# A change to a kernel

A Trainium2 kernel in Tile. Each change is traced through the code before it is run; then its result is given, and at the end why.

## The inputs

From the reference program:

~~~python
kernel_name = 'mk_flamingo_gated_d4_seqx_r8_c6f1cf'
~~~

The reference program's inputs, by name, type and shape:

~~~text
x: float32 [4, 256, 128]
ctx_1024: float32 [4, 256, 128]
mask_BxSxS2_bk0: bool [4, 256, 256]
g_xattn: float32 [4]
g_ffn: float32 [4]
L0_xattn_Wq: float32 [128, 128]
L0_xattn_Wk: float32 [128, 128]
L0_xattn_Wv: float32 [128, 128]
L0_xattn_Wo: float32 [128, 128]
L0_ffn_W_Q: float32 [128, 128]
L0_ffn_W_K: float32 [128, 128]
L0_ffn_W_O: float32 [128, 128]
L0_ffn_W_inv: float32 [128, 128]
L0_ffn_V_fwd: float32 [8, 128, 64]
L0_ffn_W_fwd: float32 [8, 128, 64]
L0_ffn_U_fwd: float32 [8, 128, 64]
L0_ffn_b_fwd: float32 [8, 128]
L0_ffn_V_inv: float32 [8, 128, 64]
L0_ffn_W_inv_exp: float32 [8, 128, 64]
L0_ffn_U_inv: float32 [8, 128, 64]
L0_ffn_b_inv: float32 [8, 128]
L0_ffn_router_w1: float32 [128, 128]
L0_ffn_router_b1: float32 [128]
L0_ffn_router_w2: float32 [8, 128]
L0_ffn_router_b2: float32 [8]
L0_ffn_alpha_bi: float32 []
L0_ffn_expert_bias: float32 [8]
L1_xattn_Wq: float32 [1024, 128]
L1_xattn_Wkv: float32 [2048, 128]
L1_xattn_Wo: float32 [128, 1024]
L1_xattn_nbias: float32 [1]
L1_ffn_centroids: float32 [8, 128]
L1_ffn_gamma: float32 [8, 128]
L1_ffn_beta: float32 [8, 128]
L1_ffn_W1: float32 [8, 512, 128]
L1_ffn_b1: float32 [8, 512]
L1_ffn_W2: float32 [8, 128, 512]
L1_ffn_b2: float32 [8, 128]
L2_ffn_kernel: float32 [128, 128]
L2_ffn_bias: float32 [128]
L2_ffn_a: float32 [128, 16]
L2_ffn_b: float32 [16, 128]
L3_xattn_ln_l_w: float32 [128]
L3_xattn_ln_l_b: float32 [128]
L3_xattn_ln_c_w: float32 [128]
L3_xattn_ln_c_b: float32 [128]
L3_xattn_Wq: float32 [128, 1024]
L3_xattn_Wkv: float32 [128, 2048]
L3_xattn_Wo: float32 [1024, 128]
L3_xattn_bo: float32 [128]
L3_ffn_gate_w: float32 [8, 128]
L3_ffn_gate_k: float32 [8, 128, 512]
L3_ffn_up_k: float32 [8, 128, 512]
L3_ffn_down_k: float32 [8, 512, 128]
L3_ffn_sh_gate: float32 [128, 256]
L3_ffn_sh_up: float32 [128, 256]
L3_ffn_sh_down: float32 [256, 128]
~~~

## The kernel

This version passes the check below. Parts that the changes do not touch are left out, as marked.

~~~python
import math
from contextlib import ExitStack
import numpy as np
import concourse.bass as bass
import concourse.tile as tile
from concourse import bass_isa, mybir
from concourse._compat import with_exitstack
from concourse.masks import make_identity
F32 = mybir.dt.float32
U8 = mybir.dt.uint8
I32 = mybir.dt.int32
AF = mybir.ActivationFunctionType
ALU = mybir.AluOpType
AX = mybir.AxisListType
P = 128
B, S, D = 4, 256, 128
T = S // P
G = 2
GT = G * T
GN = G * S
H = 16
E = 8
EPS = 1e-5
SCALE8 = 1.0 / math.sqrt(8.0)
FEATS, PAIRS, VALUES = 20, 7, 5
BLOCK = P
LATER = 40.0
ROUND = 12582912.0
@with_exitstack
def flamingo_kernel(ctx: ExitStack, tc: tile.TileContext, a: dict, out: bass.AP):
    nc = tc.nc
    const = ctx.enter_context(tc.tile_pool(name="const", bufs=1))
    wts = ctx.enter_context(tc.tile_pool(name="wts", bufs=1))
    work = ctx.enter_context(tc.tile_pool(name="work", bufs=2))
    small = ctx.enter_context(tc.tile_pool(name="small", bufs=4))
    dram = ctx.enter_context(tc.tile_pool(name="dram", bufs=2, space=bass.MemoryType.DRAM))
    psum = ctx.enter_context(tc.tile_pool(name="psum", bufs=2, space=bass.MemoryType.PSUM))
    def ps_mm(shape, name):
        return psum.tile(shape, F32, tag="mm", name=name, bufs=6)
    def ps_sum(shape, g, name):
        return psum.tile(shape, F32, tag=f"sum{g}", name=name, bufs=1)
    def ps_pair(name):
        return [ps_mm([P, 512], f"{name}_{i}") for i in range(2)]
    def feat(name):
        return work.tile([P, GN], F32, tag="feat", name=name, bufs=FEATS)
    def feat2(name):
        return feat(name).rearrange("p (c q) -> p c q", c=2)
    def pair(shape, name):
        return work.tile(shape, F32, tag="pr", name=name, bufs=PAIRS)
    def tokens(name):
        return work.tile([P, S], F32, tag="s1k", name=name, bufs=4)
# ... lines 52 to 63 left out
    def load(name, shape, src, tag=None):
# ... lines 65 to 73 left out
    def load_wide(i, src, down=False):
# ... lines 75 to 83 left out
    early = wts.tile([P, 7, D], F32, tag="small", name="early", bufs=1)
# ... lines 85 to 91 left out
    f0 = {n: load_early(2 + i, n) for i, n in enumerate(("L0f_WQT", "L0f_WKT", "L0f_WinvT", "L0f_WOT", "L0f_w1T"))}
# ... lines 93 to 105 left out
    ctx_tm = load("ctx_tm", [P, B, T, D], a["ctx"].rearrange("b (t p) d -> p b t d", p=P))
# ... lines 107 to 112 left out
    centT = load("centT", [P, E], a["L1f_centT"])
# ... lines 114 to 119 left out
    lnlw = load("lnlw", [P, 1], a["L3x_ln_l_w"])
    lnlb = load("lnlb", [P, 1], a["L3x_ln_l_b"])
    lncw = load("lncw", [P, 1], a["L3x_ln_c_w"])
    lncb = load("lncb", [P, 1], a["L3x_ln_c_b"])
    bo3 = load("bo3", [1, D], a["L3x_bo"])
    gwT = load("gwT", [P, E], a["L3f_gate_wT"])
    ident = const.tile([P, P], F32, name="ident")
# ... lines 127 to 157 left out
    nc.gpsimd.memset(neghalf, -0.5)
# ... lines 159 to 165 stand in the diff
    row8 = tokens("row8")[:, 0:P].rearrange("p (j e) -> p j e", j=4)
# ... lines 167 to 172 left out
        t = work.tile([P, T, H, 32], F32, tag="va", name=f"va_{name}", bufs=VALUES)
# ... lines 174 to 176 left out
    tg = const.tile([P, 8], F32, name="tg")
# ... lines 178 to 185 left out
    nc.vector.tensor_reduce(wmax, wk2, AX.X, ALU.max, apply_absolute_value=True)
# ... lines 187 to 192 left out
    wq2 = const.tile([P, D], F32, name="wq2")
# ... lines 194 to 223 stand in the diff
        o = feat(name)
        evac(o, pp)
        return o
    def attention8(batches, start, finish, layer):
        rows = [slice(32 * j, 32 * j + 32) for j in range(4)]
# ... lines 229 to 239 stand in the diff
                    for j, r in enumerate(rows):
                        nc.tensor.matmul(
                            self.sc[j][:, qt, :],
                            lhsT=self.qp[c // 2][r, c % 2, qt * P : (qt + 1) * P],
                            rhs=self.kp[c // 2][r, c % 2, :],
                            start=True,
                            stop=True,
# ... lines 247 to 258 stand in the diff
                nc.vector.tensor_tensor(self.qm[c // 2][:, c % 2, :], pm, self.qp[c // 2][:, c % 2, :], ALU.add)
            def weights(self, c):
                st = [ps_mm([P, T, S], f"st_{self.name}_{c}_{j}") for j in range(4)]
# ... lines 262 to 271 left out
                for n in range(2):
                    pw = pair([P, 2, T, S], f"pw_{self.name}_{c}_{n}")
                    for i in range(2):
                        nc.scalar.activation(pw[:, i], st[2 * n + i], AF.Exp, scale=SCALE8)
                    out.append(pw)
                return out
            def values(self, c, pw):
                if c % 2 == 0:
                    self.po = ps_sum([P, 2, S], self.b // G, f"po_{self.name}_{c}")
                for kt in range(T):
                    for j, r in enumerate(rows):
                        nc.tensor.matmul(
                            self.po[r, c % 2, :],
                            lhsT=self.va[:, kt, 4 * c + j, :],
                            rhs=pw[j // 2][:, j % 2, kt, :],
                            start=(kt == 0),
                            stop=(kt == T - 1),
                        )
# ... lines 290 to 296 stand in the diff
                    pf = ps_mm([P, H, 32], f"pfo_{self.name}_{t}")
# ... lines 298 to 303 left out
                    nc.vector.reciprocal(rs[:, t, :], pf[:, :, 8])
# ... lines 305 to 346 stand in the diff
            for ci in range(2):
                c = 2 * cp + ci
# ... lines 349 to 352 left out
        def project(self, cp):
            self.qh[cp] = self.wide(self.wq, self.qT, cp, "qh")
            self.kh[cp] = self.wide(self.wkv, self.srcT, cp, "kh")
        def project_values(self, n):
            va = self.va[n] = work.tile([P, T, 8, 64], F32, tag="va", name=f"va_{self.name}_{n}", bufs=VALUES)
# ... lines 358 to 367 left out
        def scores(self, c):
# ... lines 369 to 378 left out
                    )
# ... lines 380 to 397 stand in the diff
                        ps[32 * k : 32 * k + 32, :],
                        lhsT=tri[:, P : P + 32],
                        rhs=pr[k // 2][:, k % 2, kt * S : (kt + 1) * S],
# ... lines 401 to 408 stand in the diff
            else:
                nc.vector.tensor_scalar(rs, ps, self.eps, None, ALU.add)
                nc.vector.reciprocal(rs, rs)
        def divide(self, cp):
            pb = ps_mm([P, 2, S], f"pb_{self.name}_{cp}")
            for ci in range(2):
                nc.tensor.matmul(pb[:, ci, :], lhsT=sel64[:, ci, :], rhs=self.rs[cp], start=True, stop=True)
            nc.vector.tensor_tensor(self.oT[cp], self.oT[cp], pb, ALU.mult)
        def output(self):
            pf = ps_mm([P, T, D], f"pf_{self.name}")
            for t in range(T):
                if self.bias is not None:
                    nc.tensor.matmul(pf[:, t, :], lhsT=ones, rhs=self.bias, start=True, stop=False)
                for c in range(8):
                    nc.tensor.matmul(
# ... lines 424 to 426 left out
                        start=(c == 0 and self.bias is None),
                        stop=(c == 7),
# ... lines 429 to 472 stand in the diff
        nc.vector.tensor_tensor(o, o, idx8, ALU.mult)
        first = small.tile([P, GT], F32, tag="first", name=f"first_{name}")
# ... lines 475 to 477 left out
    def softmax8(lg, n, name):
        m = small.tile([P, n], F32, tag="smm", name=f"smm_{name}")
# ... lines 480 to 485 stand in the diff
        nc.vector.tensor_tensor(lg, lg, s.unsqueeze(2).to_broadcast([P, n, E]), ALU.mult)
# ... lines 487 to 489 left out
    for layer, k in ((1, 1), (3, 2)):
        for g in range(B // G):
            t = dram.tile([blocks(k) * BLOCK, D], F32, tag=f"rows{layer}", name=f"rows_f{layer}_{g}")
            zeroed = nc.sync.dma_start(
                out=t.rearrange("(j p) d -> p j d", p=P), in_=zero.unsqueeze(1).to_broadcast([P, blocks(k), D])
# ... lines 495 to 502 stand in the diff
            self.xs = {}
            hot = hots[0]
            if len(hots) == 2:
                hot = small.tile([P, GT, E], F32, tag="hot12", name=f"hot_{name}", bufs=2)
# ... lines 507 to 509 left out
            for i in range(2):
                nc.tensor.matmul(
                    pc[:, i].rearrange("p t e -> p (t e)"),
                    lhsT=tri[:, i * P : (i + 1) * P],
                    rhs=hf,
# ... lines 515 to 520 stand in the diff
                nc.vector.tensor_tensor(cum[:, t + 1, :], pc[:, 1, t, :], cum[:, t, :], ALU.add)
            blk = small.tile([P, E], F32, tag="blk", name=f"blk_{name}", bufs=2)
# ... lines 523 to 528 stand in the diff
            nc.vector.tensor_reduce(first, bb, AX.X, ALU.add)
            nc.vector.scalar_tensor_tensor(blk, blk, float(BLOCK), first, ALU.mult, ALU.add)
# ... lines 531 to 534 left out
            for i, h in enumerate(hots):
                at = small.tile([P, GT, E], F32, tag="at", name=f"at_{name}_{i}", bufs=2)
                nc.vector.tensor_tensor(at, base, h, ALU.mult)
                sf = small.tile([P, GT], F32, tag="sf", name=f"sf_{name}_{i}", bufs=2)
                nc.vector.tensor_reduce(sf, at, AX.X, ALU.add)
                si = small.tile([P, GT], I32, tag="si", name=f"si_{name}_{i}", bufs=4)
# ... lines 541 to 546 stand in the diff
            )
            es = small.tile([1, 16], F32, tag="es", name=f"es_{name}", bufs=2)
# ... lines 549 to 554 stand in the diff
                    slots_of[self.name][0],
                    bass.IndirectOffsetOnAxis(ap=self.slots[i][:, t : t + 1], axis=0),
# ... lines 557 to 571 left out
        def fetch(self, j):
            k = min(self.n, j + 4)
            t = self.xs[j // 4] = feat(f"xs_{self.name}_{j}").rearrange("p (j d) -> p j d", j=4)
            read = nc.sync.dma_start(out=t[:, 0 : k - j, :], in_=self.rv[:, j:k, :])
            for w in self.writes:
                self.need(read, w)
        def expert(self, j, engines):
            return nc.values_load(
                self.experts[0:1, j : j + 1],
                engines=engines,
                min_val=0,
                max_val=E - 1,
                skip_runtime_bounds_check_because="a count of ones that was held to E - 1",
            )
        def run(self, width, weights, down_weights, turn, up, cost):
            name, n = self.name, self.n
# ... lines 588 to 610 stand in the diff
                        py, lhsT=h[:, f, :], rhs=wd[:, f * P : (f + 1) * P], start=(f == 0), stop=(f == 3)
                    )
                if j % 4 == 0:
                    ys[0] = feat(f"ys_{name}_{j}").rearrange("p (j d) -> p j d", j=4)
# ... lines 615 to 634 stand in the diff
                for t in range(GT):
# ... lines 636 to 640 left out
    def start0(b):
        cb = ctxT[:, b * S : (b + 1) * S]
        qp, kp = [feat2(f"qp0_{b}_{n}") for n in range(2)], [feat2(f"kp0_{b}_{n}") for n in range(2)]
        va = values8(f"a0_{b}")
        xT = tokens(f"xT0_{b}")
        def keys(n):
            pt = ps_mm([P, 2, S], f"pk0_{b}_{n}")
            for ci in range(2):
                nc.tensor.matmul(pt[:, ci, :], lhsT=wk0[:, 2 * n + ci, :], rhs=cb, start=True, stop=True)
            nc.scalar.activation(kp[n], pt, AF.Identity, bias=ones8)
        def queries(n):
            pt = ps_mm([P, 2, S], f"pq0_{b}_{n}")
            for ci in range(2):
                nc.tensor.matmul(pt[:, ci, :], lhsT=wq0[:, 2 * n + ci, :], rhs=xT, start=True, stop=True)
            nc.scalar.copy(qp[n], pt)
        def values():
            pv = ps_mm([P, T, H, 8], f"pv0_{b}")
            for t in range(T):
                nc.tensor.matmul(
                    pv[:, t].rearrange("p h e -> p (h e)"),
                    lhsT=cb[:, t * P : (t + 1) * P],
                    rhs=wv0,
                    start=True,
# ... lines 664 to 709 stand in the diff
            plg.rearrange("p r t e -> p (r t) e"),
# ... lines 711 to 719 stand in the diff
            for t in range(GT):
# ... lines 721 to 724 left out
            evac(w_, pw)
            wT.append(w_)
# ... lines 727 to 733 stand in the diff
                nc.sync.dma_start(
# ... lines 735 to 737 left out
        def products(n, wb):
# ... lines 739 to 742 left out
            pr = feat(f"f0pr_{g}_{n}")
# ... lines 744 to 748 left out
        po = ps_sum([P, GN], g, f"f0po_{g}")
# ... lines 750 to 753 left out
        behind = []
        for n in range(8):
            if n + 2 < 8:
                wbs.append(spread(n + 2))
            behind.append((n, products(n, wbs.pop(0))))
# ... lines 759 to 775 stand in the diff
            pr = pair([P, 2, 512], f"pr_{name}")
            for jj in range(2):
                nc.vector.scalar_tensor_tensor(pr[:, jj, :], sc[jj], 0.125, neg, ALU.mult, ALU.add)
# ... lines 779 to 809 stand in the diff
        for t in range(GT):
# ... lines 811 to 822 stand in the diff
            nc.vector.tensor_scalar(xT, pt, st[:, 516:517], st[:, 517:518], ALU.mult, ALU.add)
        def up(st, xT, name):
# ... lines 825 to 828 left out
            for f in range(4):
                bf = st[:, 512 + f : 513 + f]
                if f < 2:
                    nc.scalar.activation(h[:, f, :], pp[:, f, :], AF.Relu, bias=bf)
                else:
# ... lines 834 to 845 stand in the diff
        xpad = pair([P, T, 4, 4, 32], f"xpad_{b}")
        def keys(n):
            nc.gpsimd.dma_start(out=kp[n], in_=a["L2x_ctxT"][:, b, 2 * n : 2 * n + 2, :])
            nc.scalar.activation(kp[n], kp[n], AF.Identity, bias=ones8)
        def queries(n):
            pt = ps_mm([P, 2, S], f"pq2_{b}_{n}")
            for ci in range(2):
                for t in range(T):
                    nc.tensor.transpose(
                        pt[:, ci, t * P : (t + 1) * P], xpad[:, t, 2 * n + ci].rearrange("p j e -> p (j e)"), ident
                    )
# ... lines 857 to 882 stand in the diff
            nc.vector.tensor_scalar(pr[:, jj, :], sc[jj], 88.0, -88.0, ALU.min, ALU.max)
        nc.scalar.activation(pr, pr, AF.Exp, scale=0.125)
        return pr
    def affine_transposed(src, w, bias, name, tag):
        pt = ps_mm([P, S], f"pt_{name}")
        for t in range(T):
# ... lines 889 to 928 stand in the diff
        nc.vector.tensor_tensor(dst, pp[1], sl, ALU.mult)
    def feed3(g):
        r, xT, weight = groups3[g]
        hs = [feat(f"f3hs_{g}_{f}") for f in range(2)]
        for f in range(2):
            fs = slice(f * P, (f + 1) * P)
            pp = ps_pair(f"pp_f3sh_{g}_{f}")
# ... lines 936 to 942 stand in the diff
                nc.tensor.matmul(
                    py[:, t, :], lhsT=hs[f][:, t * P : (t + 1) * P], rhs=shared["shd"][:, f, :], start=(f == 0), stop=(f == 1)
# ... lines 945 to 951 stand in the diff
# ... lines 952 to 976 left out
# ... lines 977 to 986 stand in the diff
            late = wts.tile([P, 7, D], F32, tag="small", name="late", bufs=1)
            shared["shg"] = late[:, 0:2, :].rearrange("p c d -> p (c d)")
            shared["shu"] = late[:, 2:4, :].rearrange("p c d -> p (c d)")
            shared["shd"] = late[:, 4:6, :]
# ... lines 991 to 1020 stand in the diff
# ... lines 1021 to 1109 left out
~~~

## The check

Each version is built for the chip and then run in the instruction-level simulator with its race detector on. The run must end, and the outputs must be finite and agree with the reference within bounds. A version can fail by a data race, a semaphore race, a deadlock, NaN or inf, wrong values, a read of memory that it has not written, or a refusal by the build. The simulator fills memory that was never written with NaN and refuses most reads of bytes that still belong to an earlier tile. Tile gives a tile its slot at its first write; tiles of one tag take their slots in the order in which the code first writes them, while other ready work may be reordered; a deadlock over slots is found when the kernel is built.

## Change 1, to the kernel above

~~~diff
--- before.py
+++ after.py
@@ -159,7 +159,7 @@
     ones = const.tile([1, P], F32, name="ones")
     nc.gpsimd.memset(ones, 1.0)
     nmx = []
-    for i in range(2):
+    for i in range(4):
         t = const.tile([P, T, 4, 32], F32, name=f"nmx{i}")
         nc.gpsimd.memset(t, 0.0)
         nmx.append(t)
@@ -194,30 +194,54 @@
     nc.vector.tensor_scalar(wq2, wk2, rscale, ROUND, ALU.mult, ALU.add)
     nc.vector.tensor_scalar(wq2, wq2, ROUND, 7.0, ALU.subtract, ALU.min)
     nc.vector.tensor_scalar(wq2, wq2, -8.0, wscale, ALU.max, ALU.mult)
+    streams, now = [], [0.0]
+    class Stream:
+        def __init__(self, steps, later=0.0):
+            self.steps, self.at, self.done = steps, now[0] + later, False
+            streams.append(self)
+    def run_streams():
+        while streams:
+            s = min(streams, key=lambda s: s.at)
+            now[0] = s.at
+            cost = next(s.steps, None)
+            if cost is None:
+                s.done = True
+                streams.remove(s)
+            else:
+                s.at += cost
+    def joined(*others):
+        while not all(s.done for s in others):
+            yield 0.5
+    HOP = 0.7
     def layernorm(src, dst, name):
-        st = small.tile([P, T, 6], F32, tag="bnst", name=f"st_{name}")
-        mv = small.tile([P, T, 2], F32, tag="bnmv", name=f"mv_{name}")
-        for t in range(T):
+        n = src.shape[1]
+        st = small.tile([P, n, 6], F32, tag="bnst", name=f"st_{name}")
+        mv = small.tile([P, n, 2], F32, tag="bnmv", name=f"mv_{name}")
+        for t in range(n):
             nc.vector.bn_stats(st[:, t, :], src[:, t, :])
+        for t in range(n):
             nc.vector.bn_aggr(mv[:, t, :], st[:, t, :])
-        ve = small.tile([P, T], F32, tag="bnve", name=f"ve_{name}")
+        ve = small.tile([P, n], F32, tag="bnve", name=f"ve_{name}")
         nc.gpsimd.tensor_scalar(ve, mv[:, :, 1], EPS, None, ALU.add)
-        rs = small.tile([P, T], F32, tag="bnrs", name=f"rs_{name}")
+        rs = small.tile([P, n], F32, tag="bnrs", name=f"rs_{name}")
         nc.gpsimd.tensor_tensor(rs, ve, neghalf, ALU.pow)
-        for t in range(T):
+        yield 2.2
+        for t in range(n):
             o, i = dst(t), src[:, t, :]
             if len(o.shape) > 2:
                 i = i.rearrange("p (c j e) -> p c j e", c=4, j=4)
             nc.vector.tensor_scalar(o, i, mv[:, t, 0:1], rs[:, t : t + 1], ALU.subtract, ALU.mult)
+        yield HOP
     def normed(src, name, tag="ln"):
         o = work.tile([P, T, D], F32, tag=tag, name=name, bufs=4 if tag == "fe" else 2)
-        layernorm(src, lambda t: o[:, t, :], name)
+        yield from layernorm(src, lambda t: o[:, t, :], name)
         return o
     def transposed(dst, src, name):
         pt = ps_mm([P, S], f"pt_{name}")
         for t in range(T):
             nc.tensor.transpose(pt[:, t * P : (t + 1) * P], src[:, t, :], ident)
         evac(dst, pt)
+        yield HOP
     def project(w, src, name):
         pp = ps_mm([P, GN], f"pp_{name}")
         nc.tensor.matmul(pp, lhsT=w, rhs=src, start=True, stop=True)
@@ -229,11 +253,10 @@
         class Batch:
             def __init__(self, b):
                 self.b, self.name = b, f"a{layer}_{b}"
-                self.qp, self.kp, self.va, self.pieces = start(b)
+                self.qp, self.kp, self.va, steps = start(b)
+                self.begun = Stream(steps)
                 self.oT, self.qm = {}, {}
-            def begin(self, n):
-                for _ in range(min(n, len(self.pieces))):
-                    self.pieces.pop(0)()
+                self.nmx = nmx[2 * (b % 2) : 2 * (b % 2) + 2]
             def scores(self, c):
                 self.sc = [ps_mm([P, T, S], f"sc_{self.name}_{c}_{j}") for j in range(4)]
                 for qt in range(T):
@@ -247,12 +270,12 @@
                         )
             def maxima(self, c):
                 for j in range(4):
-                    nc.vector.tensor_reduce(nmx[c % 2][:, :, j, 8], self.sc[j], AX.X, ALU.max, negate=True)
+                    nc.vector.tensor_reduce(self.nmx[c % 2][:, :, j, 8], self.sc[j], AX.X, ALU.max, negate=True)
             def less_max(self, c):
                 pm = ps_mm([P, S], f"pm_{self.name}_{c}")
                 for t in range(T):
                     nc.tensor.transpose(
-                        pm[:, t * P : (t + 1) * P], nmx[c % 2][:, t].rearrange("p j e -> p (j e)"), ident
+                        pm[:, t * P : (t + 1) * P], self.nmx[c % 2][:, t].rearrange("p j e -> p (j e)"), ident
                     )
                 if c % 2 == 0:
                     self.qm[c // 2] = feat2(f"qm_{self.name}_{c}")
@@ -290,7 +313,8 @@
                 if c % 2 == 1:
                     self.oT[c // 2] = feat2(f"oTp_{self.name}_{c}")
                     nc.scalar.copy(self.oT[c // 2], self.po)
-            def divided(self):
+            def finished(self):
+                yield HOP
                 o = tokens(f"o_{self.name}").rearrange("p (t h e) -> p t h e", t=T, h=H)
                 rs = small.tile([P, T, H], F32, tag="rs", name=f"rs_{self.name}")
                 for t in range(T):
@@ -305,42 +329,40 @@
                     nc.vector.tensor_tensor(
                         o[:, t], pf[:, :, 0:8], rs[:, t, :].unsqueeze(2).to_broadcast([P, H, 8]), ALU.mult
                     )
-                return o.rearrange("p t h e -> p t (h e)")
-        def after(a, c, pw):
-            a.values(c, pw)
-            if c == 3:
-                finish(a.b, a.divided())
-        a = Batch(batches[0])
-        for _ in range(len(a.pieces)):
-            a.begin(1)
-            yield 0.6
+                yield 1.3
+                yield from finish(self.b, o.rearrange("p t h e -> p t (h e)"))
+        a, following, behind, ends = Batch(batches[0]), None, None, []
+        yield from joined(a.begun)
         a.scores(0)
         a.maxima(0)
-        yield 3.0
-        behind, following = None, None
+        yield 2.0
         for n in range(4 * len(batches)):
             c, last = n % 4, n // 4 + 1 == len(batches)
-            if c == 1 and not last:
+            if c == 0 and not last:
                 following = Batch(batches[n // 4 + 1])
-            if following:
-                following.begin(2)
+            if c == 3 and not last:
+                yield from joined(following.begun)
             ahead = a if c < 3 else following
             a.less_max(c)
             if ahead:
                 ahead.scores((c + 1) % 4)
                 ahead.maxima((c + 1) % 4)
-            yield 1.2
+            yield 1.1
             if behind:
-                after(*behind)
+                behind[0].values(*behind[1:])
+                if behind[1] == 3:
+                    ends.append(Stream(behind[0].finished()))
             behind = (a, c, a.weights(c))
+            yield 1.8
             if c == 3:
                 a, following = following, None
-            yield 1.8
-        yield 1.5
-        after(*behind)
+        yield 1.0
+        behind[0].values(*behind[1:])
+        ends.append(Stream(behind[0].finished()))
+        yield from joined(*ends)
     class Heads64:
-        def __init__(self, b, name):
-            self.b, self.name = b, name
+        def __init__(self, b):
+            self.b = b
             self.prs, self.oT, self.rs, self.qh, self.kh, self.va = {}, {}, {}, {}, {}, {}
         def wide(self, w, src, cp, name):
             pp = ps_mm([P, 2, S], f"pw_{name}_{self.name}_{cp}")
@@ -380,18 +402,21 @@
             self.prs[c] = self.weigh(sc, f"{self.name}_{c}")
         def values(self, cp):
             po = ps_sum([P, 2, S], self.b // G, f"po_{self.name}_{cp}")
-            ps = ps_mm([P, S], f"ps_{self.name}_{cp}")
-            pr = [self.prs.pop(2 * cp + ci) for ci in range(2)]
             for ci in range(2):
                 for kt in range(T):
                     for jj in range(2):
                         nc.tensor.matmul(
                             po[64 * jj : 64 * jj + 64, ci, :],
                             lhsT=self.va[cp // 2][:, kt, 4 * (cp % 2) + 2 * ci + jj, :],
-                            rhs=pr[ci][:, jj, kt * S : (kt + 1) * S],
+                            rhs=self.prs[2 * cp + ci][:, jj, kt * S : (kt + 1) * S],
                             start=(kt == 0),
                             stop=(kt == T - 1),
                         )
+            self.oT[cp] = feat2(f"oT_{self.name}_{cp}")
+            nc.scalar.copy(self.oT[cp], po)
+        def sums(self, cp):
+            ps = ps_mm([P, S], f"ps_{self.name}_{cp}")
+            pr = [self.prs.pop(2 * cp + ci) for ci in range(2)]
             for kt in range(T):
                 for k in range(4):
                     nc.tensor.matmul(
@@ -401,8 +426,6 @@
                         start=(kt == 0),
                         stop=(kt == T - 1),
                     )
-            self.oT[cp] = feat2(f"oT_{self.name}_{cp}")
-            nc.scalar.copy(self.oT[cp], po)
             rs = self.rs[cp] = tokens(f"rs_{self.name}_{cp}")
             if self.eps is None:
                 nc.vector.reciprocal(rs, ps)
@@ -429,44 +452,47 @@
                     )
             nc.vector.scalar_tensor_tensor(x[self.b], pf, self.gate, x[self.b], ALU.mult, ALU.add)
     def attention64(batches, start, done):
-        a = start(batches[0])
-        a.project(0)
-        a.scores(0)
-        a.scores(1)
-        a.project_values(0)
-        yield 5.2
-        a.project_values(1)
-        behind, following = None, None
-        for n in range(4 * len(batches)):
-            cp, last = n % 4, n // 4 + 1 == len(batches)
-            if cp < 3:
-                a.project(cp + 1)
-                a.scores(2 * cp + 2)
-                a.scores(2 * cp + 3)
-            elif not last:
-                following.project(0)
-                following.scores(0)
-                following.scores(1)
-            yield 3.5
-            a.values(cp)
-            yield 2.6
-            if behind:
-                behind[0].divide(behind[1])
-                if behind[1] == 3:
-                    behind[0].output()
-                    yield from done(behind[0].b)
-            behind = (a, cp)
-            if cp == 1 and not last:
-                following = start(batches[n // 4 + 1])
-            if cp >= 2 and not last:
-                following.project_values(cp - 2)
-            if cp == 3:
-                a = following
-            yield 2.6
-        behind[0].divide(3)
-        behind[0].output()
-        yield 3.6
-        yield from done(behind[0].b)
+        hs = [Heads64(b) for b in batches]
+        begun, ends = {}, []
+        steps = [(h, cp) for h in hs for cp in range(4)]
+        def at(n):
+            return steps[n] if 0 <= n < len(steps) else None
+        def ended(h):
+            yield HOP
+            h.output()
+            yield 3.6 + HOP
+            yield from done(h.b)
+        for n in range(-2, len(steps) + 1):
+            if n == -2 or (n % 4 == 0 and n // 4 + 1 < len(hs)):
+                h = hs[0 if n == -2 else n // 4 + 1]
+                begun[h] = Stream(start(h))
+            two, one, this, past = at(n + 2), at(n + 1), at(n), at(n - 1)
+            if two and two[1] == 0:
+                yield from joined(begun[two[0]])
+            if one:
+                one[0].scores(2 * one[1])
+                yield 0.9
+            if two:
+                two[0].project(two[1])
+                yield 1.7
+            if this:
+                this[0].values(this[1])
+                yield 1.3
+            if one:
+                one[0].scores(2 * one[1] + 1)
+                yield 0.9
+            if this:
+                this[0].sums(this[1])
+                yield 0.9
+            if one and one[1] % 2 == 0:
+                one[0].project_values(one[1] // 2)
+                yield 1.7
+            if past:
+                past[0].divide(past[1])
+                yield 0.9
+                if past[1] == 3:
+                    ends.append(Stream(ended(past[0])))
+        yield from joined(*ends)
     def first_is_max(s, m, name):
         o = small.tile([P, GT, E], F32, tag="hot", name=f"hot_{name}")
         nc.vector.tensor_tensor(o, s, m.unsqueeze(2).to_broadcast([P, GT, E]), ALU.is_equal)
@@ -480,6 +506,7 @@
         nc.vector.tensor_reduce(m, lg, AX.X, ALU.max)
         nc.vector.tensor_tensor(lg, lg, m.unsqueeze(2).to_broadcast([P, n, E]), ALU.subtract)
         nc.scalar.activation(lg, lg, AF.Exp)
+        yield 1.0
         s = small.tile([P, n], F32, tag="sms", name=f"sms_{name}")
         nc.vector.tensor_reduce(s, lg, AX.X, ALU.add)
         nc.vector.reciprocal(s, s)
@@ -495,8 +522,10 @@
             )
             slots_of[f"f{layer}_{g}"] = t, zeroed
     class Routed:
-        def __init__(self, hots, src, g, name):
+        def __init__(self, g, name):
             self.name, self.g = name, g
+        def assign(self, hots, src):
+            name = self.name
             n = self.n = blocks(len(hots))
             rows, zeroed = slots_of[name]
             self.rv = rows.rearrange("(j p) d -> p j d", p=P)
@@ -515,6 +544,7 @@
                     start=True,
                     stop=True,
                 )
+            yield HOP
             cum = small.tile([P, GT + 1, E], F32, tag="cum", name=f"cum_{name}", bufs=2)
             nc.vector.memset(cum[:, 0, :], 0.0)
             for t in range(GT):
@@ -523,6 +553,7 @@
             nc.vector.tensor_scalar(blk, cum[:, GT, :], 0.5 * BLOCK - 0.5, 1.0 / BLOCK, ALU.add, ALU.mult)
             nc.vector.tensor_scalar(blk, blk, ROUND, None, ALU.add)
             nc.vector.tensor_scalar(blk, blk, ROUND, None, ALU.subtract)
+            yield 1.5
             bb = small.tile([P, E, E], F32, tag="bb", name=f"bb_{name}", bufs=2)
             nc.vector.tensor_tensor(bb, below, blk.unsqueeze(1).to_broadcast([P, E, E]), ALU.mult)
             first = small.tile([P, E], F32, tag="first8", name=f"first_{name}", bufs=2)
@@ -541,6 +572,7 @@
                 nc.vector.tensor_copy(si, sf)
                 self.slots.append(si)
                 self.moves += [(i, t, src) for t in range(GT)]
+            yield 1.5
             ef = small.tile([1, 16, E], F32, tag="ef", name=f"ef_{name}", bufs=2)
             nc.vector.scalar_tensor_tensor(
                 ef, nth, float(BLOCK), blk[0:1].unsqueeze(1).to_broadcast([1, 16, E]), ALU.mult, ALU.is_ge
@@ -549,6 +581,7 @@
             nc.vector.tensor_reduce(es, ef, AX.X, ALU.add)
             self.experts = small.tile([1, 16], I32, tag="ei", name=f"ei_{name}", bufs=2)
             nc.vector.tensor_scalar(self.experts, es, float(E - 1), None, ALU.min)
+            yield from self.dispatch()
         def dispatch(self):
             for i, t, src in self.moves:
                 write = nc.gpsimd.indirect_dma_start(
@@ -588,23 +621,26 @@
             back = dram.tile([n * BLOCK, D], F32, tag=f"back{len(self.slots)}", name=f"back_{name}")
             bv = back.rearrange("(j p) d -> p j d", p=P)
             ys = {}
+            wds = {}
+            def ask(j):
+                if j >= n:
+                    return
+                e = self.expert(j, [mybir.EngineType.SP])
+                wd = wds[j] = work.tile([P, 512], F32, tag="wd", name=f"wd_{name}_{j}", bufs=4)
+                nc.sync.dma_start(out=wd, in_=down_weights[bass.ds(e, 1), :, :].rearrange("o p n -> (o p) n"))
+                if j % 4 == 2 and j + 2 < n:
+                    self.fetch(j + 2)
             def before(j):
-                if j % 4 == 0 and j + 4 < n:
-                    self.fetch(j + 4)
-                e = self.expert(j, [mybir.EngineType.SP])
-                wd = work.tile([P, 512], F32, tag="wd", name=f"wd_{name}_{j}", bufs=4)
-                nc.sync.dma_start(out=wd, in_=down_weights[bass.ds(e, 1), :, :].rearrange("o p n -> (o p) n"))
                 e = self.expert(j, [mybir.EngineType.DVE])
                 st = pair([P, width], f"st_{name}_{j}")
                 nc.vector.tensor_copy(st, weights[:, bass.ds(e, 1), 0:width].rearrange("p o n -> p (o n)"))
                 pt = ps_mm([P, P], f"pt_{name}_{j}")
-                turned = nc.tensor.transpose(pt, self.xs[j // 4][:, j % 4, :], ident)
-                if j == 0:
-                    tc.keep_in_program_order(turned)
+                nc.tensor.transpose(pt, self.xs[j // 4][:, j % 4, :], ident)
                 xT = work.tile([P, P], F32, tag="xT", name=f"xT_{name}_{j}", bufs=3)
                 turn(xT, st, pt)
-                return st, xT, wd
-            def down(j, h, wd):
+                return st, xT
+            def down(j, h):
+                wd = wds.pop(j)
                 py = ps_sum([P, D], self.g, f"py_{name}_{j}")
                 for f in range(4):
                     nc.tensor.matmul(
@@ -615,20 +651,23 @@
                 nc.scalar.copy(ys[0][:, j % 4, :], py)
                 if j % 4 == 3 or j == n - 1:
                     nc.sync.dma_start(out=bv[:, j // 4 * 4 : j + 1, :], in_=ys[0][:, 0 : j % 4 + 1, :])
-            self.fetch(0)
-            yield 4.0
+            ask(0)
+            ask(1)
+            yield 1.0
             ready, behind = before(0), None
+            yield 2.0
             for j in range(n):
-                st, xT, wd = ready
+                st, xT = ready
+                ask(j + 2)
                 if j + 1 < n:
                     ready = before(j + 1)
                 h = up(st, xT, f"{name}_{j}")
                 if behind:
                     down(*behind)
-                behind = (j, h, wd)
+                behind = (j, h)
                 yield cost
             down(*behind)
-            yield 3.0
+            yield 4.0
             self.out = []
             for i, si in enumerate(self.slots):
                 y = feat(f"yg_{name}_{i}").rearrange("p (t d) -> p t d", t=GT)
@@ -664,46 +703,57 @@
                     stop=True,
                 )
             evac(va[:, :, :, 0:8], pv)
-        def turn():
-            transposed(xT, normed(x[b], f"x0a_{b}"), f"x0_{b}")
-        return qp, kp, va, [turn, lambda: keys(0), values, lambda: queries(0), lambda: keys(1), lambda: queries(1)]
+        def steps():
+            keys(0)
+            xn = yield from normed(x[b], f"x0a_{b}")
+            yield from transposed(xT, xn, f"x0_{b}")
+            queries(0)
+            yield 1.0
+            values()
+            yield 0.4
+            keys(1)
+            yield 0.9
+            queries(1)
+            yield 0.9
+        return qp, kp, va, steps()
     def finish0(b, o):
         oT = tokens(f"oT0_{b}")
-        transposed(oT, o, f"o0_{b}")
+        yield from transposed(oT, o, f"o0_{b}")
         pf = ps_mm([P, T, D], f"pf0_{b}")
         for t in range(T):
             nc.tensor.matmul(pf[:, t, :], lhsT=oT[:, t * P : (t + 1) * P], rhs=wo0, start=True, stop=True)
         nc.vector.scalar_tensor_tensor(x[b], pf, tg[:, 0:1], x[b], ALU.mult, ALU.add)
+        yield 1.2
     def feed0(g):
         xT = feat(f"f0x_{g}")
         cT = feat(f"f0c_{g}")
         pc = ps_mm([P, GN], f"f0pc_{g}")
         for i in range(G):
-            xn = normed(x[G * g + i], f"x0f_{g}_{i}")
-            transposed(xT[:, i * S : (i + 1) * S], xn, f"f0_{g}_{i}")
+            xn = yield from normed(x[G * g + i], f"x0f_{g}_{i}")
+            yield from transposed(xT[:, i * S : (i + 1) * S], xn, f"f0_{g}_{i}")
             nc.tensor.matmul(pc[:, i * S : (i + 1) * S], lhsT=xn[:, 0, :], rhs=tri, start=True, stop=False)
             nc.tensor.matmul(
                 pc[:, i * S + P : (i + 1) * S], lhsT=xn[:, 1, :], rhs=tri[:, 0:P], start=False, stop=True
             )
+        q0 = project(f0["L0f_WQT"], xT, f"f0q_{g}")
         evac(cT, pc)
-        yield 2.0
-        q0 = project(f0["L0f_WQT"], xT, f"f0q_{g}")
+        yield 1.4
+        k0 = project(f0["L0f_WKT"], cT, f"f0k_{g}")
         qs = [q0, project(f0["L0f_WinvT"], q0, f"f0iq_{g}")]
-        yield 0.9
-        k0 = project(f0["L0f_WKT"], cT, f"f0k_{g}")
+        yield 1.4
         ks = [k0, project(f0["L0f_WinvT"], k0, f"f0ik_{g}")]
-        yield 0.9
         plg = ps_mm([P, 2, GT, E], f"f0lg_{g}")
         for br in range(2):
             ph = ps_mm([P, GN], f"f0ph_{g}_{br}")
             nc.tensor.matmul(ph, lhsT=f0["L0f_w1T"], rhs=qs[br], start=True, stop=True)
             hT = feat(f"f0h_{g}_{br}")
             nc.scalar.activation(hT, ph, AF.Gelu, bias=b1c0)
+            yield 1.5
             for t in range(GT):
                 nc.tensor.matmul(
                     plg[:, br, t, :], lhsT=hT[:, t * P : (t + 1) * P], rhs=w2T0, start=True, stop=True
                 )
-            yield 1.2
+        yield HOP
         lg = small.tile([P, 2 * GT, E], F32, tag="lg", name=f"f0w_{g}")
         nc.vector.tensor_tensor(
             lg,
@@ -711,9 +761,9 @@
             rbias0.unsqueeze(1).to_broadcast([P, 2 * GT, E]),
             ALU.add,
         )
-        softmax8(lg, 2 * GT, f"f0_{g}")
+        yield from softmax8(lg, 2 * GT, f"f0_{g}")
         nc.vector.tensor_scalar(lg[:, GT:, :], lg[:, GT:, :], alpha0, None, ALU.mult)
-        yield 3.0
+        yield 1.0
         wT, wdv = [], []
         for br in range(2):
             pw = ps_mm([E, GN], f"f0pw_{g}_{br}")
@@ -727,7 +777,7 @@
             wd = dram.tile([E, GN], F32, tag="wd", name=f"f0wd_{g}_{br}")
             nc.sync.dma_start(out=wd, in_=w_)
             wdv.append(wd.rearrange("(c h) n -> h c n", h=2))
-        yield 3.0
+        yield 6.0
         def spread(n):
             wb = feat(f"f0wb_{g}_{n}")
             for h in range(2):
@@ -759,17 +809,22 @@
             if len(behind) > 3:
                 summed(*behind.pop(0))
             yield 2.6
+        yield 2.0
         for args in behind:
             summed(*args)
+            yield 0.9
         oT = feat(f"f0o_{g}")
         evac(oT, po)
+        yield HOP
         pf = ps_mm([P, GT, D], f"f0pf_{g}")
         for t in range(GT):
             nc.tensor.matmul(pf[:, t, :], lhsT=oT[:, t * P : (t + 1) * P], rhs=f0["L0f_WOT"], start=True, stop=True)
         for t in range(GT):
             xt = x[G * g + t // T][:, t % T, :]
             nc.vector.scalar_tensor_tensor(xt, pf[:, t, :], gn0[:, t % T : t % T + 1], xt, ALU.mult, ALU.add)
-    def start1(b):
+        yield 1.2
+    def start1(a):
+        b = a.b
         neg = work.tile([P, 512], F32, tag="neg", name=f"neg_{b}")
         nc.vector.tensor_scalar(neg, maskT[:, b].rearrange("p t q -> p (t q)"), -1e32, None, ALU.mult)
         def sparse(sc, name):
@@ -779,31 +834,37 @@
             nc.scalar.activation(pr, pr, AF.Relu, bias=nb1)
             nc.gpsimd.tensor_tensor(pr, pr, pr, ALU.mult)
             return pr
-        a = Heads64(b, f"a1_{b}")
+        a.name = f"a1_{b}"
         a.weigh, a.eps, a.wq, a.wkv, a.wo, a.bias, a.gate = sparse, 1e-32, wq1, wkv1, wo1, None, tg[:, 1:2]
         a.srcT = ctxT[:, b * S : (b + 1) * S]
-        xn = normed(x[b], f"x1a_{b}")
+        xn = yield from normed(x[b], f"x1a_{b}")
         a.qT = work.tile([P, S], F32, tag="qT", name=f"xT1_{b}")
-        transposed(a.qT, xn, f"x1_{b}")
-        return a
+        yield from transposed(a.qT, xn, f"x1_{b}")
     groups1, groups3 = {}, {}
+    normed1, normed3 = {}, {}
+    def prepare1(b):
+        fe = yield from normed(x[b], f"x1f_{b}", tag="fe")
+        feT = tokens(f"f1x_{b}")
+        yield from transposed(feT, fe, f"f1x_{b}")
+        psc = ps_mm([P, T, E], f"f1sc_{b}")
+        for t in range(T):
+            nc.tensor.matmul(psc[:, t, :], lhsT=feT[:, t * P : (t + 1) * P], rhs=centT, start=True, stop=True)
+        yield HOP
+        sc = small.tile([P, T, E], F32, tag="lgb", name=f"f1s_{b}")
+        nc.vector.tensor_copy(sc, psc)
+        ne = yield from normed(fe, f"x1n_{b}", tag="ne")
+        normed1[b] = fe, ne, sc
     def route1(g):
-        fe, feT = [], feat(f"f1x_{g}")
+        fe, ne, scs = zip(*(normed1[G * g + i] for i in range(G)))
+        sc = small.tile([P, GT, E], F32, tag="lg", name=f"f1s_{g}")
         for i in range(G):
-            f = normed(x[G * g + i], f"x1f_{g}_{i}", tag="fe")
-            transposed(feT[:, i * S : (i + 1) * S], f, f"f1x_{g}_{i}")
-            fe.append(f)
-        ne = [normed(f, f"x1n_{g}_{i}", tag="ne") for i, f in enumerate(fe)]
-        psc = ps_mm([P, GT, E], f"f1sc_{g}")
-        for t in range(GT):
-            nc.tensor.matmul(psc[:, t, :], lhsT=feT[:, t * P : (t + 1) * P], rhs=centT, start=True, stop=True)
-        sc = small.tile([P, GT, E], F32, tag="lg", name=f"f1s_{g}")
-        nc.vector.tensor_copy(sc, psc)
+            nc.vector.tensor_copy(sc[:, i * T : (i + 1) * T, :], scs[i])
         m = small.tile([P, GT], F32, tag="smm", name=f"f1m_{g}")
         nc.vector.tensor_reduce(m, sc, AX.X, ALU.max)
         hot = first_is_max(sc, m, f"f1_{g}")
-        r = Routed([hot], lambda t: ne[t // T][:, t % T, :], g, f"f1_{g}")
-        yield from r.dispatch()
+        yield 0.5
+        r = Routed(g, f"f1_{g}")
+        yield from r.assign([hot], lambda t: ne[t // T][:, t % T, :])
         al = small.tile([P, GT], F32, tag="al", name=f"f1al_{g}")
         nc.scalar.activation(al, m, AF.Sigmoid)
         pw = ps_mm([E, GN], f"f1pw_{g}")
@@ -811,12 +872,15 @@
             nc.tensor.matmul(pw[:, t * P : (t + 1) * P], lhsT=hot[:, t, :], rhs=ident, start=True, stop=True)
         hotT = feat(f"f1hT_{g}")[0:E, :]
         evac(hotT, pw)
+        yield 1.5
         pb = ps_mm([P, GT, D], f"f1pb_{g}")
         for t in range(GT):
             nc.tensor.matmul(pb[:, t, :], lhsT=hotT[:, t * P : (t + 1) * P], rhs=b2r, start=True, stop=True)
         acc = work.tile([P, GT, D], F32, tag="acc", name=f"f1acc_{g}")
         nc.vector.tensor_copy(acc, pb)
         groups1[g] = (r, fe, al, acc)
+        r.fetch(0)
+        yield 4.0
     def feed1(g):
         r, fe, al, acc = groups1[g]
         def turn(xT, st, pt):
@@ -834,12 +898,13 @@
                     nc.vector.tensor_scalar(h[:, f, :], pp[:, f, :], bf, 0.0, ALU.add, ALU.max)
             return h
         yield from r.run(518, shared["we1"], a["L1f_down"], turn, up, 1.9)
-        tc.keep_in_program_order(nc.vector.tensor_tensor(acc, acc, r.out[0], ALU.add))
+        nc.vector.tensor_tensor(acc, acc, r.out[0], ALU.add)
         for t in range(GT):
             ft = fe[t // T][:, t % T, :]
             xt = x[G * g + t // T][:, t % T, :]
             nc.vector.scalar_tensor_tensor(acc[:, t, :], acc[:, t, :], al[:, t : t + 1], ft, ALU.mult, ALU.add)
             nc.vector.scalar_tensor_tensor(xt, acc[:, t, :], tg[:, 5:6], xt, ALU.mult, ALU.add)
+        yield 1.5
     def start2(b):
         qp, kp = [feat2(f"qp2_{b}_{n}") for n in range(2)], [feat2(f"kp2_{b}_{n}") for n in range(2)]
         va = values8(f"a2_{b}")
@@ -857,26 +922,35 @@
             nc.scalar.copy(qp[n], pt)
         def values():
             nc.gpsimd.tensor_copy(va[:, :, :, 0:8], ctx_tm[:, b].rearrange("p t (h e) -> p t h e", e=8))
-        def pad():
+        def steps():
+            keys(0)
             nc.gpsimd.memset(xpad, 0.0)
-            layernorm(x[b], lambda t: xpad[:, t, :, :, 0:8], f"x2a_{b}")
-        return qp, kp, va, [pad, lambda: keys(0), values, lambda: queries(0), lambda: keys(1), lambda: queries(1)]
+            yield from layernorm(x[b], lambda t: xpad[:, t, :, :, 0:8], f"x2a_{b}")
+            queries(0)
+            values()
+            yield 1.2
+            keys(1)
+            queries(1)
+            yield 1.2
+        return qp, kp, va, steps()
     def finish2(b, o):
         nc.vector.scalar_tensor_tensor(x[b], o, tg[:, 2:3], x[b], ALU.mult, ALU.add)
-        xn = normed(x[b], f"x2f_{b}")
+        xn = yield from normed(x[b], f"x2f_{b}")
         xT = tokens(f"xT2_{b}")
-        transposed(xT, xn, f"x2_{b}")
+        yield from transposed(xT, xn, f"x2_{b}")
         pz = ps_mm([16, S], f"pz_{b}")
         nc.tensor.matmul(pz, lhsT=wa2, rhs=xT, start=True, stop=True)
         z = work.tile([17, S], F32, tag="z", name=f"z_{b}", bufs=1)
         nc.gpsimd.memset(z, 1.0)
         evac(z[0:16, :], pz)
+        yield 1.2
         pf = ps_mm([P, T, D], f"pf2_{b}")
         for t in range(T):
             ts = slice(t * P, (t + 1) * P)
             nc.tensor.matmul(pf[:, t, :], lhsT=xT[:, ts], rhs=wq2, start=True, stop=False)
             nc.tensor.matmul(pf[:, t, :], lhsT=z[:, ts], rhs=wb2, start=False, stop=True)
         nc.vector.scalar_tensor_tensor(x[b], pf, tg[:, 6:7], x[b], ALU.mult, ALU.add)
+        yield 1.7
     def clipped_exp(sc, name):
         pr = pair([P, 2, 512], f"pr_{name}")
         for jj in range(2):
@@ -889,40 +963,52 @@
             nc.tensor.transpose(pt[:, t * P : (t + 1) * P], src[:, t, :], ident)
         o = work.tile([P, S], F32, tag=tag, name=name)
         nc.vector.tensor_scalar(o, pt, w, bias, ALU.mult, ALU.add)
+        yield HOP
         return o
-    def start3(b):
-        h = Heads64(b, f"a3_{b}")
-        h.weigh, h.eps, h.wq, h.wkv, h.wo, h.bias, h.gate = clipped_exp, None, shared["wq"], shared["wkv"], shared["wo"], bo3, tg[:, 3:4]
-        cn = normed(ctx_tm[:, b], f"c3_{b}")
-        h.srcT = affine_transposed(cn, lncw, lncb, f"cT3_{b}", "cT")
-        xl = normed(x[b], f"x3a_{b}")
-        ll = normed(xl, f"x3l_{b}")
-        h.qT = affine_transposed(ll, lnlw, lnlb, f"lT3_{b}", "qT")
-        return h
+    def start3(h):
+        b = h.b
+        h.name = f"a3_{b}"
+        h.weigh, h.eps, h.bias, h.gate = clipped_exp, None, bo3, tg[:, 3:4]
+        h.wq, h.wkv, h.wo = shared["wq"], shared["wkv"], shared["wo"]
+        xl = yield from normed(x[b], f"x3a_{b}")
+        ll = yield from normed(xl, f"x3l_{b}")
+        h.qT = yield from affine_transposed(ll, lnlw, lnlb, f"lT3_{b}", "qT")
+        cn = yield from normed(ctx_tm[:, b], f"c3_{b}")
+        h.srcT = yield from affine_transposed(cn, lncw, lncb, f"cT3_{b}", "cT")
+    def prepare3(b):
+        g, i = b // G, b % G
+        if i == 0:
+            xTs[g] = feat(f"f3x_{g}")
+        xT = xTs[g][:, i * S : (i + 1) * S]
+        xn = yield from normed(x[b], f"x3f_{b}", tag="ne")
+        yield from transposed(xT, xn, f"f3_{b}")
+        plg = ps_mm([P, T, E], f"f3lg_{b}")
+        for t in range(T):
+            nc.tensor.matmul(plg[:, t, :], lhsT=xT[:, t * P : (t + 1) * P], rhs=gwT, start=True, stop=True)
+        yield HOP
+        sc = small.tile([P, T, E], F32, tag="lgb", name=f"f3s_{b}")
+        nc.vector.tensor_copy(sc, plg)
+        yield from softmax8(sc, T, f"f3_{b}")
+        normed3[b] = xn, sc
+    xTs = {}
     def route3(g):
-        xT = feat(f"f3x_{g}")
-        xs = []
+        xs, scs = zip(*(normed3[G * g + i] for i in range(G)))
+        sc = small.tile([P, GT, E], F32, tag="lg", name=f"f3s_{g}")
         for i in range(G):
-            xn = normed(x[G * g + i], f"x3f_{g}_{i}", tag="ne")
-            transposed(xT[:, i * S : (i + 1) * S], xn, f"f3_{g}_{i}")
-            xs.append(xn)
-        plg = ps_mm([P, GT, E], f"f3lg_{g}")
-        for t in range(GT):
-            nc.tensor.matmul(plg[:, t, :], lhsT=xT[:, t * P : (t + 1) * P], rhs=gwT, start=True, stop=True)
-        sc = small.tile([P, GT, E], F32, tag="lg", name=f"f3s_{g}")
-        nc.vector.tensor_copy(sc, plg)
-        softmax8(sc, GT, f"f3_{g}")
+            nc.vector.tensor_copy(sc[:, i * T : (i + 1) * T, :], scs[i])
         m = small.tile([P, GT], F32, tag="top", name=f"f3m_{g}")
         nc.vector.tensor_reduce(m, sc, AX.X, ALU.max)
         hot1 = first_is_max(sc, m, f"f3a_{g}")
         rest = small.tile([P, GT, E], F32, tag="rest", name=f"f3r_{g}")
         nc.vector.scalar_tensor_tensor(rest, hot1, -2.0, sc, ALU.mult, ALU.add)
+        yield 1.5
         m2 = small.tile([P, GT], F32, tag="top", name=f"f3m2_{g}")
         nc.vector.tensor_reduce(m2, rest, AX.X, ALU.max)
         hot2 = first_is_max(rest, m2, f"f3b_{g}")
-        r = Routed([hot1, hot2], lambda t: xs[t // T][:, t % T, :], g, f"f3_{g}")
-        groups3[g] = (r, xT, (m, m2))
-        yield from r.dispatch()
+        yield 1.0
+        r = Routed(g, f"f3_{g}")
+        groups3[g] = (r, xTs[g], (m, m2))
+        yield from r.assign([hot1, hot2], lambda t: xs[t // T][:, t % T, :])
     def gated(dst, pp, name):
         sl = feat(f"sl_{name}")
         nc.scalar.activation(sl, pp[0], AF.Silu)
@@ -936,7 +1022,7 @@
             nc.tensor.matmul(pp[0], lhsT=shared["shg"][:, fs], rhs=xT, start=True, stop=True)
             nc.tensor.matmul(pp[1], lhsT=shared["shu"][:, fs], rhs=xT, start=True, stop=True)
             gated(hs[f], pp, f"f3sh_{g}_{f}")
-        yield 3.5
+            yield 1.8
         py = ps_mm([P, GT, D], f"py_f3s_{g}")
         for t in range(GT):
             for f in range(2):
@@ -945,7 +1031,8 @@
                 )
         acc = work.tile([P, GT, D], F32, tag="acc", name=f"f3acc_{g}")
         nc.scalar.copy(acc, py)
-        yield 6.0
+        r.fetch(0)
+        yield 4.0
         def turn(xT, st, pt):
             nc.vector.tensor_copy(xT, pt)
         def up(st, xT, name):
@@ -977,10 +1064,10 @@
     shared = {}
     def chain(g):
         batches = [G * g + i for i in range(G)]
-        def done(route):
-            return lambda b: route(g) if b == batches[-1] else ()
-        yield from attention8(batches, start0, finish0, 0)
-        yield 4.0
+        if g == 0:
+            yield from joined(*[Stream(attention8([b], start0, finish0, 0), 4.0 * b) for b in batches])
+        else:
+            yield from attention8(batches, start0, finish0, 0)
         yield from feed0(g)
         if g == 1:
             shared["we1"] = expert_weights("we1", 518, a["L1f_experts"])
@@ -991,30 +1078,24 @@
             nc.sync.dma_start(out=shared["shg"], in_=a["L3f_sh_gate"])
             nc.sync.dma_start(out=shared["shu"], in_=a["L3f_sh_up"])
             nc.sync.dma_start(out=shared["shd"], in_=a["L3f_sh_down"].rearrange("(c p) d -> p c d", p=P))
-        yield 4.0
-        yield from attention64(batches, start1, done(route1))
+        yield from attention64(batches, start1, prepare1)
         if g == 1:
             shared["wq"] = load("wq3", [P, 1024], a["L3x_Wq"], tag="xwq")
             shared["wkv"] = load("wkv3", [P, 2048], a["L3x_Wkv"], tag="xwkv")
             shared["wo"] = load("wo3", [P, 8, D], a["L3x_Wo"].rearrange("(c p) d -> p c d", p=P), tag="xwo")
-        yield 8.0
+        yield from route1(g)
         yield from feed1(g)
         if g == 1:
             shared["we3"] = expert_weights("we3", 1024, a["L3f_experts"])
-        yield 4.0
         yield from attention8(batches, start2, finish2, 2)
-        yield 4.0
-        yield from attention64(batches, start3, done(route3))
+        yield from attention64(batches, start3, prepare3)
+        yield from route3(g)
         yield from feed3(g)
-    def weave(streams):
-        while streams:
-            s = min(streams, key=lambda s: s[0])
-            cost = next(s[1], None)
-            if cost is None:
-                streams.remove(s)
-            else:
-                s[0] += cost
-    weave([[LATER * g, chain(g)] for g in range(B // G)])
+    ET = mybir.EngineType
+    with tc.manual_schedule(engines={ET.PE, ET.DVE, ET.Activation, ET.SP}):
+        for g in range(B // G):
+            Stream(chain(g), LATER * g)
+        run_streams()
 def _laid_out(i):
     n = {k: np.asarray(v) for k, v in i.items()}
     def heads(w):
~~~

### Trace

1. The diff, in order.
 - `nmx`: four const tiles instead of two, [P, T, 4, 32] F32, 1 KiB per partition each.
 - `Stream`, `run_streams`, `joined`: generators ordered by a virtual time `at`; `now[0]` is the time of the running one.
 - `layernorm`, `normed`, `transposed`, `softmax8`, `affine_transposed`: become generators with yields.
 - `Batch`: start steps run as a stream; `self.nmx` is picked by `b % 2`; `divided` becomes `finished`, run as its own stream.
 - `attention8` loop: new yields, `joined`, `ends`.
 - `Heads64`: `values` split from `sums`; `attention64` becomes a pipeline over `steps`.
 - `Routed`: `assign` replaces constructor work; `run` gains `ask` and `wds`; tag `wd` has 4 bufs.
 - `start0/1/2/3`, `finish0/2`, `feed0/1/3`: yields added and reordered.
 - `prepare1`, `prepare3`: per-batch halves of routing, with a new tag `lgb`.
 - `chain`: for g = 0, first attention runs as two streams, one per batch, offset `4.0 * b`.
 - End: `manual_schedule` for PE, DVE, Activation and SP, around `run_streams()`.

2. `nmx`. Batches 0 and 2 use tiles 0 and 1; batches 1 and 3 use 2 and 3. Batches 0 and 1 now overlap, and their tiles differ. Chain 1 runs later with batch 2, which can use the same tiles as batch 0. Each use is `maxima` writing column 8 and, a yield later, `less_max` transposing it. Could batch 2's `maxima(0)` fall between batch 0's `maxima` and `less_max`? Chain 1 starts at 40.0, so this needs batch 0 of layer 0 to be alive then; step 5 places its last values at 21.6. Layer 2 of chain 0 against chain 1's layers is not fixed by small numbers, so the question stays open for later times. Growth is 2 KiB; the SBUF total cannot be formed, since many allocations are left out.

3. PSUM capacity. `ps_mm` has `bufs=6`, and `ps_sum` has `tag=f"sum{g}"` with `bufs=1` for two values of g. 6 + 1 + 1 = 8 banks, which is all of PSUM, eight 2 KiB banks per partition in the Trainium skill's page "PSUM — Partial Sum Buffer". `po` is [P, 2, S] F32: 2 × 256 × 4 = 2048 bytes, one bank. So `sum0` has exactly one slot.

4. Who uses `sum0`? In `Batch.values`: `if c % 2 == 0: self.po = ps_sum([P, 2, S], self.b // G, ...)`. With G = 2, b = 0 and b = 1 both give `sum0`. The tile is written by `values(c)` for even c, again by `values(c + 1)`, and is read by `nc.scalar.copy(self.oT[c // 2], self.po)` under `if c % 2 == 1`. It therefore stays live across one trip of the loop, over yields. Before the change the batches of a group were consecutive inside one `attention8`, so one `po` closed before the next opened. Now `chain(0)` runs `Stream(attention8([b], start0, finish0, 0), 4.0 * b) for b in batches`. Do the two live ranges cross?

5. Times for b = 0, starting at 0. `Batch` makes `begun` at 0. The steps of `start0` cost 2.2 + 0.7 (layernorm), 0.7 (`transposed`), 1.0, 0.4, 0.9, 0.9: sum 6.8. `joined` polls every 0.5, so it sees `done` at 7.0. `scores(0)` and `maxima(0)` are emitted at 7.0; `yield 2.0` gives 9.0.
 - n = 0: `less_max(0)` at 9.0, `weights(0)` at 10.1, next 11.9.
 - n = 1: `values(0)` at 13.0, opening po A0; next 14.8.
 - n = 2: `values(1)` at 15.9, copy, A0 closed; next 17.7.
 - n = 3: `values(2)` at 18.8, opening A2; next 20.6.
 - after the loop, `yield 1.0`: `values(3)` at 21.6, closing A2.

6. Times for b = 1. Its stream begins at 4.0 and its steps end at 10.8. Polls fall at 4.0, 4.5, ... 11.0, so everything is 4.0 later: `values(0)` at 17.0 opens B0; `values(1)` at 19.9 closes B0; `values(2)` at 22.8; `values(3)` at 25.6.

7. Emission order on PE around these times: B.values(0) at 17.0, A.values(2) at 18.8, B.values(1) at 19.9, A.values(3) at 21.6. B0 is live over [17.0, 19.9] and A2 is first written at 18.8, within it. Could a float rounding of a poll shift this? A slip is 0.5, and the margins are 1.8 from below and 1.1 from above, so the crossing stands.

8. Could the scheduler escape by moving instructions? A2's first writer, the matmul of A.values(2), needs the only slot of `sum0`. B0 gives that slot back only after all its accessors: the matmuls of B.values(1) and the ScalarE copy behind them. Those matmuls are emitted after A.values(2) on the same engine. `with tc.manual_schedule(engines={ET.PE, ET.DVE, ET.Activation, ET.SP})` covers PE; by its name and use, and with the streams themselves supplying the order, PE keeps the written order. Then A.values(2) waits for B0's release, the release waits for B.values(1), and B.values(1) is queued behind A.values(2). The builder's handling of `manual_schedule` is not printed; under this reading the cycle is closed.

9. Could B.values(0) be the one still waiting, so the order is otherwise harmless? It takes the slot after A0's copy, emitted at 15.9, so it gets the slot and holds it. Nothing printed copies B0 out earlier than `c % 2 == 1`.

10. Chain 1 in layer 0: `attention8(batches, ...)` is one stream; `values(3)` of batch 2 precedes `values(0)` of batch 3, so `sum1` closes first. In `attention64`, `values(cp)` opens and copies `po` in the same step, with no yield between. In `run`, `down` opens `py` and copies it at once. `f0po` opens after both streams of the first attention are joined. Only the split first attention crosses.

11. Other new pieces. `wds`: `ask(0)`, `ask(1)`, then `ask(j + 2)` before `down(j - 1)`. At j = 2, entries 1 to 4 are held, four tiles against 4 bufs, so a group alone fits. Both groups share `wd`, but group times are about 40 apart, and whether they meet depends on costs partly unseen. `self.prs` in `sums` is popped after both reads. `h.name` is set at the head of `start1` and `start3`, before the first `wide`. `neghalf` keeps width T because `src.shape[1]` is 2 in each call. These give no earlier certain fault.

12. Forecast. The crossing of B0 and A2 on the single `sum0` slot does not depend on engine timing, only on the fixed virtual times, so it outranks the open questions on `nmx` and `wd`. The build should find PE waiting on a slot whose release lies behind it in its own queue: a deadlock.

Verdict before the run: it deadlocks (chance of passing: 5 in 100).

### Result

The version deadlocked.

~~~text
DeadlockException: Deadlock detected!
Tile z_1_4407 (needed by I-4408, InstMemset from kernel.py::944) is waiting for a slot of tag 'z' of pool 'work' (bufs=1); all of that tag's slots are held by z_0_4182.
Tile po_a0_0_2_568 (needed by I-569, InstMatmult from kernel.py::306) is waiting for a slot of tag 'sum0' of pool 'psum' (bufs=1); all of that tag's slots are held by po_a0_1_0_537.
If the tiles on a line above must be live at the same time, raise bufs= for their tag or give some of them another tag.
  line 1187, in kernel: with tile.TileContext(nc) as tc:
~~~

## Trying a fix

Steps 4 to 8 found it: po_a0_1_0_537 (B0) holds the one sum0 slot when po_a0_0_2_568 (A2) needs it. The z_1_4407 line is likely the same stall, since z_0_4182's readers queue on PE. Batch 1 of layer 0 needs sum1, unused until chain 1.

~~~diff
--- before.py
+++ after.py
@@ -301,5 +301,5 @@
             def values(self, c, pw):
                 if c % 2 == 0:
-                    self.po = ps_sum([P, 2, S], self.b // G, f"po_{self.name}_{c}")
+                    self.po = ps_sum([P, 2, S], min(self.b, 1) if layer == 0 else self.b // G, f"po_{self.name}_{c}")
                 for kt in range(T):
                     for j, r in enumerate(rows):
~~~

In layer 0, batch 0 keeps sum0 and batch 1 takes sum1, while batches 2 and 3 stay on sum1. Batch 1 copies its last po after 25.6, and chain 1 starts at 40.0, so neither tag sees crossing lifetimes there. PSUM stays at eight banks and SBUF does not grow. The remaining risk is a later crossing on feat, s1k, wd or mm between the two chains, which this first stall may have hidden. Chance of passing: 60 in 100.

The patched version passed the check.

The run confirms that a separate tag for batch 1 in layer 0 removes the deadlock, and that the `z` line needed no repair; the patched version was not run on a chip. The patch cures the fault and keeps both streams overlapped. It gives up some independence: batch 1 borrows `sum1`, which is safe while no `po` of chain 1 is opened between the first write and the copy of one of batch 1's, and no `po` of batch 1 within one of chain 1's. A smaller `LATER` could bring such a crossing back.

## Why change 1 failed

With `bufs=1`, the next tile's first write waits for every use of the tile that holds the slot. Under a fixed engine order this deadlocks when one of those uses is queued behind that first write on its engine, or waits for work that is. It cannot happen where the last use is written before the next tile's first write and no use waits, directly or through other work, for that write or for work queued behind it. `self.po` spans two calls of `values`, with yields between them. Before the change, one `attention8` generator ran a group's batches one after the other, so each `po` closed before the next opened.

On a chip. The build stops while the instructions are being ordered, so no program exists and nothing reaches a chip.

The trace in hindsight. The forecast was right, and by the right cause. Step 7 decided it, and its order recounts correctly from the yields. Step 8 rested on a reading of `manual_schedule`, whose handling is not printed; the deadlock supports that reading for PE. Step 2 puts one yield between `maxima` and `less_max`; that holds only for the first pair of a stream, since inside the loop the yields of 1.1 and 1.8 both stand between them, but the forecast did not use it. The trace did not foresee the `z` line, which the patched version, with `z` unchanged, shows to be no independent fault. The open questions on `nmx` in step 2 and on `wd` across groups in step 11 concern lines that the patched version keeps, so its pass closes them for this check.

To carry over. When work that ran in one generator is split into interleaved streams under a fixed engine order, take each tag whose tiles stay live across a yield, place the first writes and last uses of both streams on one timeline, and compare the number of tiles live at once with the tag's `bufs`. Where it is larger, see whether a use that would free a slot is queued behind the write that waits for it.
